# Spreading the x loads, T loads and output stores over the sync, scalar and gpsimd DMA queues, with x staged one half per pair

A Trainium2 kernel in raw Bass, reviewed for correctness before it was run.

## The reference

~~~python
import numpy as np
import jax
import jax.numpy as jnp
def _softmax(x, axis=-1):
    return jax.nn.softmax(x, axis=axis)
def _gelu(x):
    return jax.nn.gelu(x, approximate=True)
def _silu(x):
    return jax.nn.silu(x)
def _sigmoid(x):
    return jax.nn.sigmoid(x)
def _layernorm(x, axis=-1, eps=1e-05):
    m = jnp.mean(x, axis=axis, keepdims=True)
    v = jnp.var(x, axis=axis, keepdims=True)
    return (x - m) / jnp.sqrt(v + eps)
def _scatter_add(tgt, idx, src, axis=0):
    return tgt.at[idx].add(src)
def _segment_sum(src, seg, n):
    return jax.ops.segment_sum(src, seg, n)
kernel_name = 'mk_cond_resid_d1_seqx_r2_a8e0ed'
def setup_inputs(seed: int=0):
    np.random.seed(seed)
    _w = jnp.asarray
    def _rec_inputs():
        import jax
        import jax.numpy as jnp
        _rk = jax.random.key(seed)
        x = -0.0001546 + 1 * jax.random.normal(jax.random.fold_in(_rk, 1), (8, 512, 512), jnp.float32)
        _lenS = 512 - jax.random.randint(jax.random.fold_in(_rk, 7), (8,), 0, max(1, 512 // 4) + 1, jnp.int32)
        _lenS2 = 512 - jax.random.randint(jax.random.fold_in(_rk, 8), (8,), 0, max(1, 512 // 4) + 1, jnp.int32)
        itok_B_1_98 = jax.random.randint(jax.random.fold_in(_rk, 11), (8,), 1, 99, jnp.int32)
        return (x, itok_B_1_98)
    x, itok_B_1_98 = _rec_inputs()
    def _L0_cond_setup():
        import jax, jax.numpy as jnp
        import numpy as np
        B = 128
        D = 512
        K = 100
        key = jax.random.key(seed)
        kx, kt, ks = jax.random.split(key, 3)
        x = jax.random.normal(kx, (B, D, D), dtype=jnp.float32)
        T = jax.random.normal(kt, (K, D, D), dtype=jnp.float32)
        fwd_steps = jax.random.randint(ks, (B,), 1, K + 1, dtype=jnp.int64)
        return {'x': x, 'fwd_steps': fwd_steps, 'T': T}
    _L0_cond_all = _L0_cond_setup()
    _L0_cond_in = {k: v for k, v in _L0_cond_all.items() if k in ('T',)}
    del _L0_cond_all
    return {'x': x, 'itok_B_1_98': itok_B_1_98, 'L0_cond_T': _L0_cond_in['T']}
def reference(x, itok_B_1_98, L0_cond_T):
    import jax
    import jax.numpy as jnp
    def _L0_cond_ref(x, fwd_steps, T):
        import jax, jax.numpy as jnp
        import numpy as np
        B = 128
        D = 512
        K = 100
        Tb = T[fwd_steps - 1]
        return jnp.einsum('bij,bjk->bik', Tb, x)
    x = x + _L0_cond_ref(x, itok_B_1_98, L0_cond_T)
    return x
_drawn_inputs = setup_inputs
def setup_inputs(seed=0):
    import zlib
    import numpy as np
    out = dict(_drawn_inputs(seed))
    spreads = {}
    factors = {}
    for name, (base, spread) in spreads.items():
        noise = np.random.default_rng([zlib.crc32(name.encode()), seed]).standard_normal(out[name].shape)
        drawn = base * np.exp(spread * noise) if base else spread * noise
        out[name] = jnp.asarray(drawn.astype(out[name].dtype))
    for name, factor in factors.items():
        out[name] = (out[name] * factor).astype(out[name].dtype)
    return out
~~~

## The kernel before

This version passed the check below.

~~~python
import concourse.bass as bass
from concourse import mybir
from contextlib import ExitStack
def cond_resid(nc, x, itok, T, out):
    fp32 = mybir.dt.float32
    fp32r = mybir.dt.float32r
    ALU = mybir.AluOpType
    COPY = mybir.ActivationFunctionType.Copy
    B, D, _ = x.shape
    K = T.shape[0]
    P = 128
    N = D // P
    Q = 32
    G = P // Q
    UNITS = B * N
    PAIRS = UNITS // 2
    X_SLOTS, T_SLOTS, X_SETS, T_SETS, OUT_SLOTS = 4, 2, 3, 4, 2
    RADIX = 4096.0
    LEAN = 1.0 - 0.5 / RADIX
    WARM = 6
    x_part = x.rearrange("b (g u c) k -> b g c u k", g=G, c=Q)
    out_part = out.rearrange("b (g u c) k -> b g c u k", g=G, c=Q)
    T_part = T.rearrange("t (m n q) (g c) -> t g q m n c", n=N, q=Q, g=G)
    itok_row = itok.rearrange("(a b) -> a b", a=1)
    ctx = ExitStack()
    with ctx:
        sb = lambda name, shape, dt: ctx.enter_context(nc.sbuf_tensor(name, shape, dt))
        ps = lambda name, shape: ctx.enter_context(nc.psum_tensor(name, shape, fp32))
        sem = lambda name: ctx.enter_context(nc.semaphore(name))
        x_sb = [sb(f"x_sb{s}", [P, N, D], fp32) for s in range(X_SLOTS)]
        first_T = sb("first_T", [P, G, P], fp32)
        T_sb = [sb(f"T_sb{s}", [P, G, N, P], fp32) for s in range(T_SLOTS)]
        xH = [sb(f"xH{s}", [P, N, D], fp32r) for s in range(X_SETS)]
        xL = [sb(f"xL{s}", [P, N, D], fp32r) for s in range(X_SETS)]
        xD = [sb(f"xD{s}", [P, N, D], fp32r) for s in range(X_SETS)]
        TH_r = [sb(f"TH_r{s}", [P, 2, N, P], fp32r) for s in range(T_SETS)]
        TL = [sb(f"TL{s}", [P, 2, N, P], fp32r) for s in range(T_SETS)]
        TD_r = [sb(f"TD_r{s}", [P, 2, N, P], fp32r) for s in range(T_SETS)]
        out_sb = [sb(f"out_sb{s}", [P, N, D], fp32) for s in range(OUT_SLOTS)]
        eye = sb("eye", [P, P], fp32)
        turned = ps("turned", [P, 2, N, P])
        xH_copy = ps("xH_copy", [P, 2, D])
        same = [ps(f"same{i}", [P, D]) for i in range(2)]
        diff = [ps(f"diff{i}", [P, D]) for i in range(2)]
        eye_step = sem("eye_step")
        x_loaded = [sem(f"x_loaded{s}") for s in range(X_SLOTS)]
        first_T_loaded = sem("first_T_loaded")
        T_loaded = [sem(f"T_loaded{s}") for s in range(T_SLOTS)]
        turned_ready = sem("turned_ready")
        TH_ready = sem("TH_ready")
        TL_ready = sem("TL_ready")
        TD_ready = sem("TD_ready")
        xH_ready = sem("xH_ready")
        xH_copied = sem("xH_copied")
        first_xL_ready = [sem(f"first_xL_ready{n}") for n in range(N)]
        xL_ready = sem("xL_ready")
        xD_ready = sem("xD_ready")
        same_ready = sem("same_ready")
        seeded = sem("seeded")
        diff_ready = sem("diff_ready")
        sum_ready = sem("sum_ready")
        stored = [sem(f"stored{s}") for s in range(OUT_SLOTS)]
        last_stored = sem("last_stored")
        block = ctx.enter_context(nc.Block())
        def T_pairs(k):
            return [p for p in ([1, 2] if k == 0 else [k + 2]) if p < PAIRS]
        def x_halves(k):
            return [h for h in ([2, 3] if k == 0 else [k + 3]) if h < 2 * B]
        def half(tiles, h):
            return tiles[h // 2 % X_SETS][:, 2 * (h % 2):2 * (h % 2) + 2]
        def load_x(eng, b, g):
            s = b % X_SLOTS
            eng.dma_start(x_sb[s][g * Q:(g + 1) * Q], x_part[b, g]).then_inc(x_loaded[s], 16)
        def store(eng, b, g, tiles, done):
            eng.dma_start(out_part[b, g, :, tiles], out_sb[b % OUT_SLOTS][g * Q:(g + 1) * Q, tiles]).then_inc(done, 16)
        @block.sync
        def _(sp):
            def matrix(b):
                t = sp.value_load(itok_row[0:1, bass.ds(b, 1)]) - 1
                t = t + (t < 0) * K
                t = t * (t > 0)
                t = t + (t > K - 1) * (K - 1 - t)
                return sp.snap(t, min_val=0, max_val=K - 1)
            def load_T(t, b, g):
                sp.dma_start(T_sb[b % T_SLOTS][g * Q:(g + 1) * Q],
                             T_part[bass.ds(t, 1), g].rearrange("a q m n c -> (a q) m n c")
                             ).then_inc(T_loaded[b % T_SLOTS], 16)
            t = matrix(0)
            for g in range(G):
                sp.dma_start(first_T[g * Q:(g + 1) * Q],
                             T_part[bass.ds(t, 1), g, :, :, 0].rearrange("a q m c -> (a q) m c")
                             ).then_inc(first_T_loaded, 16)
            for g in range(G):
                load_T(t, 0, g)
            for g in range(G):
                load_x(sp, 1, g)
            t = matrix(1)
            for g in range(G):
                load_T(t, 1, g)
            for b in range(2, X_SLOTS):
                for g in range(G):
                    load_x(sp, b, g)
            for b in range(B):
                if b + T_SLOTS < B:
                    t = matrix(b + T_SLOTS)
                    sp.wait_ge(turned_ready, (b + 1) * N)
                    for g in range(G):
                        load_T(t, b + T_SLOTS, g)
                if b < B - 1:
                    sp.wait_ge(sum_ready, (b + 1) * N)
                    for g in range(G):
                        store(sp, b, g, slice(0, N), stored[b % OUT_SLOTS])
                    if b + X_SLOTS < B:
                        for g in range(G):
                            load_x(sp, b + X_SLOTS, g)
            sp.wait_ge(sum_ready, UNITS - 1)
            for g in range(G):
                store(sp, B - 1, g, slice(0, N - 1), last_stored)
            sp.wait_ge(sum_ready, UNITS)
            for g in range(G // 2):
                store(sp, B - 1, g, slice(N - 1, N), last_stored)
            sp.wait_ge(last_stored, 16 * 2 * G)
            for s in range(OUT_SLOTS):
                sp.wait_ge(stored[s], 16 * G * ((B - 2 - s) // OUT_SLOTS + 1))
        @block.scalar
        def _(act):
            def cut_x(b, u):
                act.wait_ge(x_loaded[b % X_SLOTS], 16 * G)
                nc.scalar.activation(xH[0][:, u], x_sb[0][:, u], COPY, scale=LEAN).then_inc(xH_ready, 1)
            def cut_x_half(h):
                b = h // 2
                act.wait_ge(x_loaded[b % X_SLOTS], 16 * G * (b // X_SLOTS + 1))
                if b >= X_SETS:
                    act.wait_ge(same_ready, (b - X_SETS + 1) * N)
                i = 2 * (h % 2)
                nc.scalar.activation(half(xH, h), x_sb[b % X_SLOTS][:, i:i + 2], COPY, scale=LEAN).then_inc(xH_ready, 2)
            def copy_xH_half(h):
                act.wait_ge(xH_ready, 2 * h + 2)
                if h > 2:
                    act.wait_ge(xD_ready, 2 * h)
                nc.scalar.activation(xH_copy[:], half(xH, h).bitcast(fp32), COPY).then_inc(xH_copied, 2)
            def cut_T(U):
                act.wait_ge(turned_ready, U + 1)
                nc.scalar.activation(TH_r[U // 2][:, U % 2], turned[:, U % 2], COPY, scale=LEAN / RADIX).then_inc(TH_ready, 1)
            def cut_T_pair(p):
                act.wait_ge(turned_ready, 2 * p + 2)
                if p >= T_SETS:
                    act.wait_ge(same_ready, 2 * (p - T_SETS) + 2)
                    act.wait_ge(TD_ready, 2 * (p - T_SETS) + 2)
                nc.scalar.activation(TH_r[p % T_SETS][:], turned[:], COPY, scale=LEAN / RADIX).then_inc(TH_ready, 2)
            def seed(U):
                act.wait_ge(same_ready, U + 1)
                if U >= 2:
                    act.wait_ge(sum_ready, U - 1)
                nc.scalar.activation(diff[U % 2][:], same[U % 2][:], COPY, scale=-(RADIX + 1.0)).then_inc(seeded, 1)
            for g in range(G):
                load_x(act, 0, g)
            cut_x(0, 0)
            cut_x(0, 1)
            cut_T(0)
            cut_x(0, 2)
            cut_x(0, 3)
            cut_T(1)
            for k in range(PAIRS):
                seed(2 * k)
                for p in T_pairs(k)[:1]:
                    cut_T_pair(p)
                for h in x_halves(k)[:1]:
                    cut_x_half(h)
                seed(2 * k + 1)
                for h in x_halves(k)[:1]:
                    copy_xH_half(h)
                for p in T_pairs(k)[1:]:
                    cut_T_pair(p)
                for h in x_halves(k)[1:]:
                    cut_x_half(h)
                    copy_xH_half(h)
            act.wait_ge(sum_ready, UNITS)
            for g in range(G // 2, G):
                store(act, B - 1, g, slice(N - 1, N), last_stored)
        @block.gpsimd
        def _(pool):
            nc.gpsimd.memset(eye[:], 0.0).then_inc(eye_step, 1)
            pool.wait_ge(eye_step, 1)
            nc.gpsimd.affine_select(out=eye[:], in_=eye[:], compare_op=ALU.not_equal, fill=1.0,
                                    base=0, pattern=[[-1, P]], channel_multiplier=1).then_inc(eye_step, 1)
            def first_xL(u):
                pool.wait_ge(xH_ready, u + 1)
                nc.gpsimd.tensor_tensor(xL[0][:, u], x_sb[0][:, u], xH[0][:, u].bitcast(fp32), ALU.subtract
                                        ).then_inc(first_xL_ready[u], 1)
            def cut_x_half(h):
                b, i = h // 2, 2 * (h % 2)
                pool.wait_ge(xH_ready, 2 * h + 2)
                nc.gpsimd.tensor_tensor(half(xL, h), x_sb[b % X_SLOTS][:, i:i + 2], half(xH, h).bitcast(fp32),
                                        ALU.subtract).then_inc(xL_ready, 2)
            def cut_T(U):
                pool.wait_ge(TL_ready, U + 1)
                nc.gpsimd.tensor_tensor(TD_r[U // 2][:, U % 2], TH_r[U // 2][:, U % 2].bitcast(fp32),
                                        TL[U // 2][:, U % 2].bitcast(fp32), ALU.subtract).then_inc(TD_ready, 1)
            def cut_T_pair(p):
                s = p % T_SETS
                pool.wait_ge(TL_ready, 2 * p + 2)
                if p >= T_SETS:
                    pool.wait_ge(diff_ready, 2 * (p - T_SETS) + 2)
                nc.gpsimd.tensor_tensor(TD_r[s][:], TH_r[s][:].bitcast(fp32), TL[s][:].bitcast(fp32), ALU.subtract
                                        ).then_inc(TD_ready, 2)
            for u in (0, 2, 3):
                first_xL(u)
            cut_T(0)
            cut_T(1)
            for k in range(PAIRS):
                for h in x_halves(k)[:1]:
                    cut_x_half(h)
                for p in T_pairs(k)[:1]:
                    cut_T_pair(p)
                for h in x_halves(k)[1:]:
                    cut_x_half(h)
                for p in T_pairs(k)[1:]:
                    cut_T_pair(p)
        @block.vector
        def _(dve):
            def first_xL(u):
                dve.wait_ge(xH_ready, u + 1)
                nc.vector.tensor_tensor(xL[0][:, u], x_sb[0][:, u], xH[0][:, u].bitcast(fp32), ALU.subtract
                                        ).then_inc(first_xL_ready[u], 1)
            def first_xD(u):
                dve.wait_ge(first_xL_ready[u], 1)
                nc.vector.scalar_tensor_tensor(xD[0][:, u], xL[0][:, u].bitcast(fp32), -RADIX,
                                               xH[0][:, u].bitcast(fp32), ALU.mult, ALU.add).then_inc(xD_ready, 1)
            def cut_x_half(h):
                dve.wait_ge(xL_ready, 2 * h - N + 2)
                dve.wait_ge(xH_copied, 2 * h - N + 2)
                if h // 2 >= X_SETS:
                    dve.wait_ge(diff_ready, (h // 2 - X_SETS + 1) * N)
                nc.vector.scalar_tensor_tensor(half(xD, h), half(xL, h).bitcast(fp32), -RADIX, xH_copy[:],
                                               ALU.mult, ALU.add).then_inc(xD_ready, 2)
            def turn(U):
                b, n = U // N, U % N
                if U == 0:
                    dve.wait_ge(first_T_loaded, 16 * G)
                    rows = first_T[:]
                else:
                    dve.wait_ge(T_loaded[b % T_SLOTS], 16 * G * (b // T_SLOTS + 1))
                    rows = T_sb[b % T_SLOTS][:, :, n]
                if U >= 2:
                    dve.wait_ge(TL_ready, U - 1)
                nc.vector.transpose(turned[:, U % 2].rearrange("p u (m q) -> p m u q", q=Q),
                                    rows.rearrange("p m (u c) -> p m u c", c=Q)).then_inc(turned_ready, 1)
            def cut_T(U):
                dve.wait_ge(TH_ready, U + 1)
                nc.vector.scalar_tensor_tensor(TL[U // 2][:, U % 2], TH_r[U // 2][:, U % 2].bitcast(fp32), -RADIX,
                                               turned[:, U % 2], ALU.mult, ALU.add).then_inc(TL_ready, 1)
            def cut_T_pair(p):
                s = p % T_SETS
                dve.wait_ge(TH_ready, 2 * p + 2)
                nc.vector.scalar_tensor_tensor(TL[s][:], TH_r[s][:].bitcast(fp32), -RADIX, turned[:],
                                               ALU.mult, ALU.add).then_inc(TL_ready, 2)
            def sum_up(U):
                b, n = U // N, U % N
                dve.wait_ge(diff_ready, U + 1)
                if n == 0 and b >= OUT_SLOTS:
                    dve.wait_ge(stored[b % OUT_SLOTS], 16 * G * (b // OUT_SLOTS))
                nc.vector.tensor_tensor(out_sb[b % OUT_SLOTS][:, n], x_sb[b % X_SLOTS][:, n], diff[U % 2][:],
                                        ALU.subtract).then_inc(sum_ready, 1)
            turn(0)
            first_xL(1)
            cut_T(0)
            first_xD(1)
            first_xD(0)
            turn(1)
            cut_T(1)
            first_xD(2)
            first_xD(3)
            for k in range(PAIRS):
                for p in T_pairs(k)[:1]:
                    turn(2 * p)
                    turn(2 * p + 1)
                if k:
                    sum_up(2 * k - 1)
                for p in T_pairs(k)[:1]:
                    cut_T_pair(p)
                sum_up(2 * k)
                for h in x_halves(k)[:1]:
                    cut_x_half(h)
                for p in T_pairs(k)[1:]:
                    turn(2 * p)
                    turn(2 * p + 1)
                    cut_T_pair(p)
                for h in x_halves(k)[1:]:
                    cut_x_half(h)
            sum_up(UNITS - 1)
        @block.tensor
        def _(pe):
            def warm_up():
                for i in range(2):
                    for j in range(N):
                        nc.tensor.matmul(diff[i][:, j * P:(j + 1) * P], eye[:], eye[:], start=(j == 0), stop=(j == N - 1))
                for _ in range(WARM):
                    nc.tensor.matmul(same[1][:, 0:P], eye[:], eye[:], start=True, stop=True)
            def multiply_same(U):
                b, n = U // N, U % N
                p, i, s = U // 2 % T_SETS, U % 2, b % X_SETS
                if U >= 2:
                    pe.wait_ge(seeded, U - 1)
                pe.wait_ge(TH_ready, U + 1)
                for j in range(N):
                    if n == 0:
                        pe.wait_ge(xH_ready, b * N + j + 1)
                    nc.tensor.matmul(same[U % 2][:], TH_r[p][:, i, j], xH[s][:, j], start=(j == 0), stop=False)
                pe.wait_ge(TL_ready, U + 1)
                for j in range(N):
                    if n == 0 and b == 0:
                        pe.wait_ge(first_xL_ready[j], 1)
                    elif n == 0:
                        pe.wait_ge(xL_ready, (b - 1) * N + j + 1)
                    done = nc.tensor.matmul(same[U % 2][:], TL[p][:, i, j], xL[s][:, j], start=False, stop=(j == N - 1))
                done.then_inc(same_ready, 1)
            def multiply_diff(U):
                b, n = U // N, U % N
                p, i, s = U // 2 % T_SETS, U % 2, b % X_SETS
                pe.wait_ge(seeded, U + 1)
                pe.wait_ge(TD_ready, U + 1)
                for j in range(N):
                    if n == 0:
                        pe.wait_ge(xD_ready, max(2, b * N + j + 1))
                    done = nc.tensor.matmul(diff[U % 2][:], TD_r[p][:, i, j], xD[s][:, j], start=False,
                                            stop=(j == N - 1), skip_group_check=True)
                done.then_inc(diff_ready, 1)
            pe.wait_ge(eye_step, 2)
            warm_up()
            for U in range(UNITS):
                multiply_same(U)
                if U:
                    multiply_diff(U - 1)
            multiply_diff(UNITS - 1)
def kernel(x, itok_B_1_98, L0_cond_T):
    import numpy as np
    import concourse.bacc as bacc
    from concourse.bass_utils import run_bass_kernel_spmd
    nc = bacc.Bacc("TRN2", target_bir_lowering=False, num_devices=1)
    arrays, args = {}, []
    for name, a in (("x", x), ("itok", itok_B_1_98), ("T", L0_cond_T)):
        arrays[name] = np.ascontiguousarray(a)
        args.append(nc.dram_tensor(name, arrays[name].shape, mybir.dt.from_np(arrays[name].dtype),
                                   kind="ExternalInput").ap())
    out = nc.dram_tensor("out", arrays["x"].shape, mybir.dt.float32, kind="ExternalOutput").ap()
    cond_resid(nc, *args, out)
    return run_bass_kernel_spmd(nc, [arrays], core_ids=[0]).results[0]["out"]
~~~

## The change

The change shortens the start-up by splitting the first x and first T transfers over three issuing engines, so that no single queue has to issue all of them. Steady-state x loads move to the scalar engine, and each batch's stores are split between sync and scalar. Sync keeps the T loads, re-indexed so that iteration `b` fetches matrix `b + 1`. The x halves are cut at one per pair, and batch 0's x gets its own semaphores, one for each kind of queue.

~~~diff
--- before.py
+++ after.py
@@ -44,8 +44,10 @@
         diff = [ps(f"diff{i}", [P, D]) for i in range(2)]
         eye_step = sem("eye_step")
         x_loaded = [sem(f"x_loaded{s}") for s in range(X_SLOTS)]
         first_T_loaded = sem("first_T_loaded")
+        first_x_loaded = sem("first_x_loaded")
+        first_x_by_pool = sem("first_x_by_pool")
         T_loaded = [sem(f"T_loaded{s}") for s in range(T_SLOTS)]
         turned_ready = sem("turned_ready")
         TH_ready = sem("TH_ready")
         TL_ready = sem("TL_ready")
@@ -64,73 +66,66 @@
         block = ctx.enter_context(nc.Block())
         def T_pairs(k):
             return [p for p in ([1, 2] if k == 0 else [k + 2]) if p < PAIRS]
         def x_halves(k):
-            return [h for h in ([2, 3] if k == 0 else [k + 3]) if h < 2 * B]
+            return [h for h in [k + 2] if h < 2 * B]
         def half(tiles, h):
             return tiles[h // 2 % X_SETS][:, 2 * (h % 2):2 * (h % 2) + 2]
-        def load_x(eng, b, g):
-            s = b % X_SLOTS
-            eng.dma_start(x_sb[s][g * Q:(g + 1) * Q], x_part[b, g]).then_inc(x_loaded[s], 16)
+        def load_x(eng, b, g, done):
+            eng.dma_start(x_sb[b % X_SLOTS][g * Q:(g + 1) * Q], x_part[b, g]).then_inc(done, 16)
+        def load_first_T(eng, t, g):
+            eng.dma_start(first_T[g * Q:(g + 1) * Q], T_part[bass.ds(t, 1), g, :, :, 0].rearrange("a q m c -> (a q) m c")
+                          ).then_inc(first_T_loaded, 16)
+        def load_T(eng, t, b, g):
+            eng.dma_start(T_sb[b % T_SLOTS][g * Q:(g + 1) * Q],
+                          T_part[bass.ds(t, 1), g].rearrange("a q m n c -> (a q) m n c")
+                          ).then_inc(T_loaded[b % T_SLOTS], 16)
         def store(eng, b, g, tiles, done):
             eng.dma_start(out_part[b, g, :, tiles], out_sb[b % OUT_SLOTS][g * Q:(g + 1) * Q, tiles]).then_inc(done, 16)
+        def matrix(eng, b):
+            t = eng.value_load(itok_row[0:1, bass.ds(b, 1)]) - 1
+            t = t + (t < 0) * K
+            t = t * (t > 0)
+            t = t + (t > K - 1) * (K - 1 - t)
+            return eng.snap(t, min_val=0, max_val=K - 1)
         @block.sync
         def _(sp):
-            def matrix(b):
-                t = sp.value_load(itok_row[0:1, bass.ds(b, 1)]) - 1
-                t = t + (t < 0) * K
-                t = t * (t > 0)
-                t = t + (t > K - 1) * (K - 1 - t)
-                return sp.snap(t, min_val=0, max_val=K - 1)
-            def load_T(t, b, g):
-                sp.dma_start(T_sb[b % T_SLOTS][g * Q:(g + 1) * Q],
-                             T_part[bass.ds(t, 1), g].rearrange("a q m n c -> (a q) m n c")
-                             ).then_inc(T_loaded[b % T_SLOTS], 16)
-            t = matrix(0)
+            t = matrix(sp, 0)
+            for g in (0, 1):
+                load_first_T(sp, t, g)
+            for g in (0, 1):
+                load_T(sp, t, 0, g)
+            t = matrix(sp, 1)
             for g in range(G):
-                sp.dma_start(first_T[g * Q:(g + 1) * Q],
-                             T_part[bass.ds(t, 1), g, :, :, 0].rearrange("a q m c -> (a q) m c")
-                             ).then_inc(first_T_loaded, 16)
-            for g in range(G):
-                load_T(t, 0, g)
-            for g in range(G):
-                load_x(sp, 1, g)
-            t = matrix(1)
-            for g in range(G):
-                load_T(t, 1, g)
-            for b in range(2, X_SLOTS):
-                for g in range(G):
-                    load_x(sp, b, g)
+                load_T(sp, t, 1, g)
             for b in range(B):
-                if b + T_SLOTS < B:
-                    t = matrix(b + T_SLOTS)
-                    sp.wait_ge(turned_ready, (b + 1) * N)
+                if b >= 1 and b + 1 < B:
+                    t = matrix(sp, b + 1)
+                    sp.wait_ge(turned_ready, b * N)
                     for g in range(G):
-                        load_T(t, b + T_SLOTS, g)
+                        load_T(sp, t, b + 1, g)
                 if b < B - 1:
                     sp.wait_ge(sum_ready, (b + 1) * N)
-                    for g in range(G):
+                    for g in (0, 1):
                         store(sp, b, g, slice(0, N), stored[b % OUT_SLOTS])
-                    if b + X_SLOTS < B:
-                        for g in range(G):
-                            load_x(sp, b + X_SLOTS, g)
             sp.wait_ge(sum_ready, UNITS - 1)
-            for g in range(G):
+            for g in (0, 1):
                 store(sp, B - 1, g, slice(0, N - 1), last_stored)
             sp.wait_ge(sum_ready, UNITS)
-            for g in range(G // 2):
+            for g in (0, 1):
                 store(sp, B - 1, g, slice(N - 1, N), last_stored)
             sp.wait_ge(last_stored, 16 * 2 * G)
             for s in range(OUT_SLOTS):
                 sp.wait_ge(stored[s], 16 * G * ((B - 2 - s) // OUT_SLOTS + 1))
         @block.scalar
         def _(act):
             def cut_x(b, u):
-                act.wait_ge(x_loaded[b % X_SLOTS], 16 * G)
+                act.wait_ge(first_x_loaded, 32)
+                act.wait_ge(first_x_by_pool, 32)
                 nc.scalar.activation(xH[0][:, u], x_sb[0][:, u], COPY, scale=LEAN).then_inc(xH_ready, 1)
             def cut_x_half(h):
                 b = h // 2
-                act.wait_ge(x_loaded[b % X_SLOTS], 16 * G * (b // X_SLOTS + 1))
+                act.wait_ge(x_loaded[b % X_SLOTS], 16 * G * ((b - 1) // X_SLOTS + 1))
                 if b >= X_SETS:
                     act.wait_ge(same_ready, (b - X_SETS + 1) * N)
                 i = 2 * (h % 2)
                 nc.scalar.activation(half(xH, h), x_sb[b % X_SLOTS][:, i:i + 2], COPY, scale=LEAN).then_inc(xH_ready, 2)
@@ -152,35 +147,57 @@
                 act.wait_ge(same_ready, U + 1)
                 if U >= 2:
                     act.wait_ge(sum_ready, U - 1)
                 nc.scalar.activation(diff[U % 2][:], same[U % 2][:], COPY, scale=-(RADIX + 1.0)).then_inc(seeded, 1)
-            for g in range(G):
-                load_x(act, 0, g)
+            for g in (2, 3):
+                load_x(act, 0, g, first_x_loaded)
+            t = matrix(act, 0)
+            for g in (2, 3):
+                load_first_T(act, t, g)
+            for g in (2, 3):
+                load_T(act, t, 0, g)
             cut_x(0, 0)
             cut_x(0, 1)
+            cut_x(0, 2)
+            for g in (2, 3):
+                load_x(act, 1, g, x_loaded[1])
             cut_T(0)
-            cut_x(0, 2)
             cut_x(0, 3)
+            for g in (0, 1):
+                load_x(act, 1, g, x_loaded[1])
             cut_T(1)
             for k in range(PAIRS):
+                b = k // 2
                 seed(2 * k)
+                for h in x_halves(k):
+                    if k:
+                        cut_x_half(h)
+                if b + 2 < B:
+                    for g in ((2, 3) if k % 2 == 0 else (0, 1)):
+                        if b >= 2:
+                            act.wait_ge(sum_ready, (b - 1) * N)
+                        load_x(act, b + 2, g, x_loaded[(b + 2) % X_SLOTS])
                 for p in T_pairs(k)[:1]:
                     cut_T_pair(p)
-                for h in x_halves(k)[:1]:
-                    cut_x_half(h)
                 seed(2 * k + 1)
-                for h in x_halves(k)[:1]:
+                if k % 2 == 0 and b:
+                    act.wait_ge(sum_ready, b * N)
+                    for g in (2, 3):
+                        store(act, b - 1, g, slice(0, N), stored[(b - 1) % OUT_SLOTS])
+                for h in x_halves(k):
+                    if not k:
+                        cut_x_half(h)
                     copy_xH_half(h)
                 for p in T_pairs(k)[1:]:
                     cut_T_pair(p)
-                for h in x_halves(k)[1:]:
-                    cut_x_half(h)
-                    copy_xH_half(h)
-            act.wait_ge(sum_ready, UNITS)
-            for g in range(G // 2, G):
-                store(act, B - 1, g, slice(N - 1, N), last_stored)
+            for n in (N - 1, N):
+                act.wait_ge(sum_ready, (B - 1) * N + n)
+                for g in (2, 3):
+                    store(act, B - 1, g, slice(0, n) if n < N else slice(n - 1, n), last_stored)
         @block.gpsimd
         def _(pool):
+            for g in (0, 1):
+                load_x(pool, 0, g, first_x_by_pool)
             nc.gpsimd.memset(eye[:], 0.0).then_inc(eye_step, 1)
             pool.wait_ge(eye_step, 1)
             nc.gpsimd.affine_select(out=eye[:], in_=eye[:], compare_op=ALU.not_equal, fill=1.0,
                                     base=0, pattern=[[-1, P]], channel_multiplier=1).then_inc(eye_step, 1)
@@ -208,15 +225,13 @@
                 first_xL(u)
             cut_T(0)
             cut_T(1)
             for k in range(PAIRS):
-                for h in x_halves(k)[:1]:
+                for p in T_pairs(k)[:-1]:
+                    cut_T_pair(p)
+                for h in x_halves(k):
                     cut_x_half(h)
-                for p in T_pairs(k)[:1]:
-                    cut_T_pair(p)
-                for h in x_halves(k)[1:]:
-                    cut_x_half(h)
-                for p in T_pairs(k)[1:]:
+                for p in T_pairs(k)[-1:]:
                     cut_T_pair(p)
         @block.vector
         def _(dve):
             def first_xL(u):
@@ -279,16 +294,14 @@
                     sum_up(2 * k - 1)
                 for p in T_pairs(k)[:1]:
                     cut_T_pair(p)
                 sum_up(2 * k)
-                for h in x_halves(k)[:1]:
+                for h in x_halves(k):
                     cut_x_half(h)
                 for p in T_pairs(k)[1:]:
                     turn(2 * p)
                     turn(2 * p + 1)
                     cut_T_pair(p)
-                for h in x_halves(k)[1:]:
-                    cut_x_half(h)
             sum_up(UNITS - 1)
         @block.tensor
         def _(pe):
             def warm_up():
~~~

## The check

The check is the build for the chip, then a run in the instruction-level simulator with its race detector on. The run must end, and the outputs must be finite and agree with the reference within bounds. The ways it can end:

A. it passes
B. a data race: two accesses to the same memory (SBUF, PSUM or DRAM) that nothing orders, a PSUM bank conflict among them
C. a semaphore race: a wait that different increments can meet, or an increment or clear that is not ordered with a wait and can change what the wait sees
D. deadlock or hang: instructions wait on each other for ever, whether the build finds the cycle, the simulator stops, or the run times out
E. NaN or inf turns up in an output or on the way
F. wrong values: finite, but they differ from the reference by more than the check allows
G. a read of memory that was never written or still holds another tile's data, or an access out of bounds
H. the build refuses the kernel: no space, an operand or instruction that the hardware rules do not allow, or a check of the builder such as low-precision accumulation
I. the chip stops the program with an error

## The review, before the run

**Least trusted: sync's T loads against its wait on sums.** Before, iteration `b` of sync's loop issued `load_T` for batch `b + 2` and only then waited on `sum_ready`. Now the load sits under `if b >= 1 and b + 1 < B` and fetches batch `b + 1`. The `turned_ready` threshold is equivalent: batch c still waits for `(c - 1) * N`. The position in sync's in-order program is not equivalent.

At b = 0 sync loads nothing and executes `sp.wait_ge(sum_ready, (b + 1) * N)`, which is 4. Batch 2's T is issued only in iteration b = 1, after that wait.

The vector program, with `T_pairs(0) = [1, 2]` and `T_pairs(k) = [k + 2]` afterwards:
- k = 0: turn 2 and 3, sum_up(0), turn 4 and 5.
- k = 1: turn 6 and 7, sum_up(1), sum_up(2). `sum_ready` is now 3.
- k = 2: p = 4, so `turn(8)` and `turn(9)` come first, then `sum_up(3)`.

`turn(8)` has b = 2 and waits for `T_loaded[0]` at 16·4·(2//2+1) = 128. Batch 0 supplied 64: two transfers from sync and two from scalar. The other 64 come only from batch 2's load. No other `load_T` call covers batch 2.

Vector therefore waits for sync's load, while sync waits for a fourth `sum_ready` increment that only `sum_up(3)`, behind `turn(8)`, can give. That is a closed cycle.

The other engines cannot break it. Scalar stops in `cut_T_pair(4)` at `turned_ready >= 10`, gpsimd waits for TL, and the tensor engine runs out of seeds. None of them loads batch 2's T or increments `sum_ready`. The cycle depends on no timing.

**Prologue up to that point.**
- `first_T_loaded` gets 2 + 2 transfers, 64, which matches `16 * G`.
- `T_loaded[0]` gets 64 from two queues and `T_loaded[1]` gets 64 from sync, enough for turns 1 to 7.
- Batch 0's x: scalar brings g = 2, 3 and gpsimd brings g = 0, 1. `cut_x` waits for 32 on each semaphore, so partial completions cannot mix. Readers on vector and gpsimd are ordered through `xH_ready`.
- Keeping `cut_T(0)` before `cut_x(0, 3)` makes no cycle: `turn(0)` needs only `first_T`.
- Gpsimd's k = 0 order (T pair 1, half 2, T pair 2) agrees with scalar and vector.

**x slots.** With batch 0 on separate semaphores, `(b - 1) // X_SLOTS + 1` gives 64 for batches 1 to 4 and 128 for 5 to 7. This matches the increments. Batch `b + 2` overwrites batch `b - 2` after `sum_ready >= (b - 1) * N`, which is the right release. From batch 2 on, each batch's loads are issued in the two pairs before its first cut.

**Stores.** Sync sends g = 0, 1 and scalar g = 2, 3, so `stored` still gains 64 per batch. `last_stored` totals eight transfers, 128, equal to `16 * 2 * G`. Sharing one semaphore between sync and scalar was already done for `last_stored`.

**Reuse of xH, xL, xD and PSUM.** The guards on `same_ready`, `diff_ready`, `xD_ready` and `seeded` are unchanged. One half per pair keeps the same order of halves, and no bank gains a new accessor.

**Build, numerics, bounds.** `matrix` now also runs on scalar with the same expressions. Its index is clamped, shapes are unchanged and the arithmetic is untouched. No new build refusal is visible.

No race is found before the stall. The old order, with the load ahead of the sum wait, is what kept the loop live.

Chances: A 3%, B 2%, C 1%, D 91%, E 0.5%, F 0.5%, G 0.5%, H 1%, I 0.5%.

Forecast: D

## The result

The version deadlocked.

~~~text
DeadlockException: Deadlock detected!
simulate(): machine quiescent with 5 timeline(s) still parked — deadlock:
  core 0 I-1318: parked on SemWait { wait: SyncWait { sync_type: semaphore, id: 123, ant_name: Some("seeded"), wait_mode: sem_ge_imm, wait_value: Some(6), wait_reg: None }, receive_overhead_ns: 12 }
  core 0 I-139: parked on SemWait { wait: SyncWait { sync_type: semaphore, id: 125, ant_name: Some("sum_ready"), wait_mode: sem_ge_imm, wait_value: Some(4), wait_reg: None }, receive_overhead_ns: 0 }
  core 0 I-563: parked on SemWait { wait: SyncWait { sync_type: semaphore, id: 110, ant_name: Some("turned_ready"), wait_mode: sem_ge_imm, wait_value: Some(10), wait_reg: None }, receive_overhead_ns: 4 }
  core 0 I-852: parked on SemWait { wait: SyncWait { sync_type: semaphore, id: 112, ant_name: Some("TL_ready"), wait_mode: sem_ge_imm, wait_value: Some(10), wait_reg: None }, receive_overhead_ns: 8 }
  core 0 I-966: parked on SemWait { wait: SyncWait { sync_type: semaphore, id: 108, ant_name: Some("T_loaded0"), wait_mode: sem_ge_imm, wait_value: Some(128), wait_reg: None }, receive_overhead_ns: 11 }
  Core 0: SP waits for DVE, DVE waits for SP.
  Core 0: SP is stuck at I-139 (DMACopy, kernel.py:83): sum_ready (Sem125) is 3 and must be >= 4. DVE I-972 (TensorTensor, kernel.py:278) would add 1, but comes 4 instructions after I-966, where DVE is stuck; 28 more instructions would add to it.
  Core 0: DVE is stuck at I-966 (EventSemaphore, just before kernel.py:262): T_loaded0 (Sem108) is 64 and must be >= 128. SP I-174 (DMACopy, kernel.py:79) would add 16, but comes 8 instructions after I-139, where SP is stuck; 11 more instructions would add to it.
  Core 0: PL is stuck at I-852 (EventSemaphore, just before kernel.py:222): TL_ready (Sem112) is 8 and must be >= 10. DVE I-974 (TensorScalarPtr, kernel.py:271) would add 2, but comes 6 instructions after I-966, where DVE is stuck; 11 more instructions would add to it.
  Core 0: ACT is stuck at I-563 (EventSemaphore, just before kernel.py:145): turned_ready (Sem110) is 8 and must be >= 10. DVE I-967 (StreamTranspose, kernel.py:262) would add 1, but comes 1 instruction after I-966, where DVE is stuck; 23 more instructions would add to it.
  Core 0: PE is stuck at I-1318 (EventSemaphore, just before kernel.py:339): seeded (Sem123) is 5 and must be >= 6. ACT I-568 (Activation, kernel.py:150) would add 1, but comes 4 instructions after I-563, where ACT is stuck; 26 more instructions would add to it.
~~~

## The repair

A later version passed the same check. Against the failing version:

~~~diff
--- before.py
+++ after.py
@@ -98,11 +98,11 @@
             for g in range(G):
                 load_T(sp, t, 1, g)
             for b in range(B):
-                if b >= 1 and b + 1 < B:
-                    t = matrix(sp, b + 1)
-                    sp.wait_ge(turned_ready, b * N)
+                if b + 2 < B:
+                    t = matrix(sp, b + 2)
+                    sp.wait_ge(turned_ready, (b + 1) * N)
                     for g in range(G):
-                        load_T(sp, t, b + 1, g)
+                        load_T(sp, t, b + 2, g)
                 if b < B - 1:
                     sp.wait_ge(sum_ready, (b + 1) * N)
                     for g in (0, 1):
~~~

## Why

The fault is the pair of lines `if b >= 1 and b + 1 < B:` and `load_T(sp, t, b + 1, g)` at their place in sync's loop. They put the T load of batch c in iteration c - 1. That is after the wait `sp.wait_ge(sum_ready, (b + 1) * N)` of iteration c - 2, which asks for (c - 1)·4 sums.

Sync in code order, from the start of the loop:
- At b = 0 the load condition is false, so the first thing is the wait for `sum_ready` >= 4, then two stores.
- At b = 1 come the index arithmetic, the wait `sp.wait_ge(turned_ready, b * N)` and the four loads of batch 2.

Vector in code order, leaving out the T and x cuts:
- k = 0: turn(2), turn(3), sum_up(0), turn(4), turn(5).
- k = 1: turn(6), turn(7), sum_up(1), sum_up(2).
- k = 2: turn(8), turn(9), then sum_up(3).

`turn(8)` is the first turn of batch 2. It waits for `T_loaded[0]` >= 16·4·2 = 128. Batch 0 gave 64, and every further increment comes from loads of batches 2, 4 and 6, all later in sync than the stuck wait.

So vector, at the wait before `turn(8)`, needs loads that stand behind sync's sum wait. Sync, at that wait, needs the fourth sum, which stands behind `turn(8)`.

The tool's numbers agree. `sum_ready` is 3 of 4 and `T_loaded0` is 64 of 128. The missing T increments number 1 + 11 = 12, which is three batches of four transfers. The missing sums number 1 + 28 = 29 of 32.

The other engines are followers:
- Scalar waits for `turned_ready` >= 10 in `cut_T_pair(4)`.
- Gpsimd waits for `TL_ready` >= 10, also for pair 4.
- Tensor waits for the sixth seed, which scalar issues after `cut_T_pair(4)`. By count that is `multiply_diff(5)`. Products 0 to 4 are then complete, so sum_up(3) already had its input and was held only by its place in the queue.

The order is one sum short for every batch c from 2 on, not only the first. Before `turn(4c)` vector has issued 4c - 5 sums, while sync asks for 4c - 4 before loading batch c.

The repair changes one block: the condition becomes `if b + 2 < B`, and the index, threshold and load move to batch `b + 2`. Batch c is now loaded in iteration c - 2, before that iteration's sum wait. The last sum wait ahead of it asks for 4(c - 2) = 4c - 8, and 4c - 5 are available.

The threshold for a given batch is the same in both versions: batch c waits for (c - 1)·4 turns. Slot reuse is therefore protected as before, and sync's wait on `turned_ready` played no part in the cycle. At b = 0 the repaired code needs four turns, which vector reaches in k = 0.

This cures the cycle and does not hide it, because no wait is removed or lowered. It is also the order of the version before the change, which loaded `b + T_SLOTS` ahead of the sum wait.

The rest of the change stayed in the repaired version and had no part in the fault: the x loads on scalar and gpsimd, the T loads on scalar, `first_x_loaded`, `first_x_by_pool`, the new `x_halves`, the split stores and the gpsimd order.

The evidence does not settle whether the change makes the kernel faster. Moving the stores behind the next load instead of re-indexing was not run.

## On a chip

Yes, by the code: the cycle lies in the program order of two engines and in semaphore counts, so no timing can avoid it. The Trainium skill page "Debugging Trainium Hangs" lists an unsatisfiable set of semaphore waits as a usual cause of a hang, which ends when the execute timeout expires. No chip run is shown.

## The review in hindsight

The forecast was right, and the tool confirms its account value by value. The deciding step was to separate the threshold from the position: "The `turned_ready` threshold is equivalent", but "The position in sync's in-order program is not equivalent." Comparing only the wait values would have passed this change, since each batch waits for the same number of turns as before.

The second step was to write out vector's order with `T_pairs(k) = [k + 2]` and find that `turn(8)` stands ahead of `sum_up(3)`. The predicted stops of scalar, gpsimd and the tensor engine also match the message.

The review worked only the first trip. The same count holds for every later batch, which it did not say, but the forecast did not need it. Its findings elsewhere are borne out in that the repaired version passed with all those lines unchanged.

## What to carry to other kernels

When a load moves to another iteration of an in-order queue, compare which waits now stand ahead of it, even if its own wait threshold is unchanged for each batch. Then write out the consumer's order for the first trip in which the load matters, and count whether every wait ahead of the load can be met by work that comes before the consumer of that load. A prefetch on the same queue as the stores has to be issued before the wait for the results that its data must let through, and still after the wait that frees its slot.
